# Gated cross-attention followed by a top-1 routed eight-expert feed-forward layer

A Trainium2 kernel in raw Bass, and a series of changes to it. Each change is traced through the code, then its result is given.

The kernel works on 2 x 1024 tokens of width 256 in 16 tiles, with five engine programs ordered only by semaphores. `steps` runs the attention as a software pipeline: steps 0 to 7 and 16 to 19 are unrolled with integer `s`, and steps 8 to 15 run in a `Fori` where `s` is symbolic. Pool scatters each row, with its routing data, into `rowbuf` by expert, and the vector engine then builds the tables that say which expert each feed-forward tile uses. Expert weights pass through `stage` in 16 pieces (`w1` and `w2` of eight experts); the scalar engine writes a piece's high fp16 part into `WALL` and counts `w_hi`, and the vector engine writes its low part and counts `w_lo`. `fsteps` pipelines the feed-forward tiles, with matmuls that read `WALL` through `part_of`, and scatters the results to `out`.

## The inputs

The reference program's inputs, by name, type and shape:

~~~text
x: float32 [2, 1024, 256]
ctx_1024: float32 [2, 77, 256]
fside_BxS2_0: float32 [2, 77]
g_xattn: float32 [1]
g_ffn: float32 [1]
L0_xattn_Wq: float32 [256, 1024]
L0_xattn_Wk: float32 [256, 1024]
L0_xattn_Wv: float32 [256, 1024]
L0_xattn_Wo: float32 [1024, 256]
L0_ffn_wr: float32 [256, 8]
L0_ffn_br: float32 [8]
L0_ffn_w1: float32 [8, 256, 1024]
L0_ffn_b1: float32 [8, 1024]
L0_ffn_w2: float32 [8, 1024, 256]
L0_ffn_b2: float32 [8, 256]
~~~

## The kernel

This version passes the check below. Parts that the changes do not touch are left out, as marked.

~~~python
import concourse.bass as bass
from concourse import mybir
from contextlib import ExitStack
F32 = mybir.dt.float32
F16 = mybir.dt.float16
BF16 = mybir.dt.bfloat16
I32 = mybir.dt.int32
U32 = mybir.dt.uint32
ALU = mybir.AluOpType
ACT = mybir.ActivationFunctionType
X_AXIS = mybir.AxisListType.X
P = 128
EPS = 1e-5
def gated_cross_attention_then_routed_ffn(nc, x, ctx_in, ind, g_attn, g_ffn, wq, wk, wv, wo,
                                          wr, br, w1, b1, w2, b2, out):
    B, NQ, D = x.shape
    KEYS = ctx_in.shape[1]
    HD = 64
    H = wq.shape[1] // HD
    NE, _, F = w1.shape
    DK = D // P
    FC = F // P
    PAIRS = H // 2
    HK = H * KEYS
    KC = -(-HK // P)
    HKP = KC * P
    T = B * NQ // P
    assert B == 2 and D == 256 and T == 16 and F == 1024 and NE == 8
    HPB = 512 // KEYS
    BANKS = [(h0, min(HPB, H - h0)) for h0 in range(0, H, HPB)]
    NB = len(BANKS)
    PPB = HPB // 2
    SC_A = 64.0
    SC_P = 1024.0
    SC_VW = 16.0
    SC_W1 = 64.0
    SC_W2 = 256.0
    NTOK = B * NQ
    CAP = NTOK + P
    NT = (NTOK + NE * (P - 1)) // P
    ROWS = 4
    RW = D + 4
    PAD_ID = 4095.0
    rowbuf = nc.dram_tensor("rowbuf", (NE * CAP + P, RW), F32, kind="Internal").ap()
    PK = 2 * KEYS
    spans = [[(a, c * P - a * PK) for a in range(PAIRS) if -P < c * P - a * PK < PK] for c in range(KC)]
    OFF = -min(o for chunk in spans for _, o in chunk)
    WID = OFF + P + max(o for chunk in spans for _, o in chunk)
    outf = out.rearrange("b n d -> (b n) d")
    FLAG = 5
    ctx = ExitStack()
    with ctx:
        def sb(name, shape, dt):
            return ctx.enter_context(nc.sbuf_tensor(name, shape, dt))
        def sem(name):
            return ctx.enter_context(nc.semaphore(name))
        WE = 2 * F
        WALL = sb("WALL", [P, NE, 4, WE], F16)
        wflat = WALL[:, :, :, :].rearrange("p e q n -> p (e q n)")
        EXP = 4 * WE
        def early(expert, n, off=0):
            a = expert * EXP + 2 * off
            return wflat[:, a:a + 2 * n].bitcast(F32)
        NBD = PAIRS * B * 2 * KEYS
# ... lines 65 to 133 left out
        kj = sb("kj", [P, NT], F32)
        vj = sb("vj", [P, NT], F32)
        etab = sb("etab", [P, NT], I32)
        rtab = sb("rtab", [P, NT], I32)
        ptab = sb("ptab", [P, NE], I32)
        ppos = sb("ppos", [P, NE], I32)
        lane = sb("lane", [P, 1], F32)
        GROUP = 4
        DIGITS = GROUP + 2
        QP = -(-(NT + FLAG) // GROUP)
        assert NE ** DIGITS < 2 ** 24
        epad = sb("epad", [P, GROUP * QP + DIGITS], F32)
        qacc = sb("qacc", [P, 2, QP], F32)
        qtab = sb("qtab", [P, QP], I32)
        sc1 = ctx.enter_context(nc.sbuf_tensor("padrow", [P, RW], F32))
        inner = ExitStack()
        def sbi(name, shape, dt):
            return inner.enter_context(nc.sbuf_tensor(name, shape, dt))
# ... lines 152 to 165 left out
        xnf = sbi("xnf", [P, 2, D], F32)
        fxh = sbi("fxh", [P, 2, DK, P], F16)
        fxl = sbi("fxl", [P, 2, DK, P], F16)
        hid = sbi("hid", [P, 2, FC, P], F32)
        hh = sbi("hh", [P, 2, FC, P], F16)
        hl = sbi("hl", [P, 2, FC, P], F16)
        yb = sbi("yb", [P, D], F32)
        yt = sbi("yt", [P, D], F32)
        yo = sbi("yo", [P, 2, D], F32)
        inner.close()
        ps = [ctx.enter_context(nc.psum_tensor(f"ps{i}", [P, 512], F32)) for i in range(8)]
        S = ps[0:NB]
        PT = ps[3:6]
        O = ps[6]
        R = ps[7]
        RT, RS, RP = R[:, 0:D], R[:, D:D + NE], O[:, D:D + NE]
        CPB = 4
        PTB = [(c0, min(CPB, KC - c0)) for c0 in range(0, KC, CPB)]
        ld_ctx, ld_wk, ld_wv, ld_wq, ld_wo = (sem(n) for n in ("ld_ctx", "ld_wk", "ld_wv", "ld_wq", "ld_wo"))
        ld_x = [sem("ld_x0"), sem("ld_x1")]
        ld_small = sem("ld_small")
        ld_b1 = sem("ld_b1")
        consts = sem("consts")
        passed = sem("passed")
        const_id = sem("const_id")
# ... lines 191 to 243 left out
        pad0 = sem("pad0")
        padded = sem("padded")
        pool_padded = sem("pool_padded")
        ld_b2 = sem("ld_b2")
        tab = sem("tab")
        tabs_ok = sem("tabs_ok")
        n_ok = sem("n_ok")
        ld_ra = [sem("ld_ra0"), sem("ld_ra1")]
        ld_rb = [sem("ld_rb0"), sem("ld_rb1")]
        f_xn = sem("f_xn")
        f_xt = sem("f_xt")
        f_xh = sem("f_xh")
        f_xl = sem("f_xl")
        f_h = sem("f_h")
        f_ge = sem("f_ge")
        f_hh = sem("f_hh")
        f_hl = sem("f_hl")
        f_y = sem("f_y")
        f_t1 = sem("f_t1")
        f_t2 = sem("f_t2")
        f_yo = sem("f_yo")
        f_id = sem("f_id")
        f_sc = [sem("f_sc0"), sem("f_sc1")]
        block = ctx.enter_context(nc.Block())
        NCONSTS = 13
        def wait(eng, s, v):
            if not isinstance(v, int) or v > 0:
                eng.wait_ge(s, v)
        def wait_apart(eng, s, v):
            wait(eng, s, v)
            eng.sem_inc(passed, 1)
        LAG = 4
        PEEL = 8
        def steps(eng, body):
            for s in range(PEEL):
                body(s, s % ROWS)
            with eng.Fori(PEEL // ROWS, T // ROWS) as q:
                for r in range(ROWS):
                    body(ROWS * q + r, r)
            for s in range(T, T + LAG):
                body(s, s % ROWS)
        VWF = KC // 2
        VW_STEPS = {0: range(0, 3), 1: range(3, VWF)}
        def vw_parts(s):
            return [(B - 1, i, i, ps[6 + i % 2]) for i in VW_STEPS.get(s, ())] if isinstance(s, int) else []
        def vw_at(i, b):
            return [v[:, b, 2 * i:2 * i + 2, :].rearrange("p c d -> p (c d)") for v in (vwh, vwl)]
        def has(s, lag):
            return not isinstance(s, int) or 0 <= s - lag < T
        FPEEL = 12
        def fsteps(eng, body):
            for s in range(FPEEL):
                body(s, s % GROUP)
            with eng.Fori(FPEEL // GROUP, NT // GROUP) as q:
                for r in range(GROUP):
                    body(GROUP * q + r, r)
            for s in range(NT - NT % GROUP, NT + FLAG):
                body(s, s % GROUP)
        PAD_SPLIT = (3, 6)
        FIRST = 4
        def fhas(s, lag):
            return not isinstance(s, int) or 0 <= s - lag < NT
        NP = 2 * NE
        AT_STEP = {1: 0, 2: 1, 3: 2, 4: 3, 16: 4, 17: 5, 18: 6, 19: 7}
        BETWEEN = range(len(AT_STEP), len(AT_STEP) + 0)
        AT_FSTEP = {p - BETWEEN.stop + 3: p for p in range(BETWEEN.stop, NP)}
        assert max(AT_FSTEP) < FPEEL
        def load_piece(p):
            if p >= 2:
                nc.sync.wait_ge(w_hi, p - 1)
                nc.sync.wait_ge(w_lo, p - 1)
            if p % 2 == 0:
                src, dst = w1[p // 2].rearrange("(k p) n -> p k n", p=P), stage[:, 0, :].rearrange(
                    "p (k n) -> p k n", k=DK)
            else:
                src, dst = w2[p // 2].rearrange("(c p) d -> p c d", p=P), stage[:, 1, :].rearrange(
                    "p (c d) -> p c d", c=FC)
            nc.sync.dma_start(dst, src).then_inc(w_in[p % 2], 16)
        def halves(p):
            place = WALL[:, p // 2, 2 * (p % 2):2 * (p % 2) + 2, :].rearrange("p q n -> p (q n)")
            if p % 2 == 0:
                return place[:, 0:WE], place[:, WE:2 * WE], stage[:, 0, :]
            place = place.rearrange("p (c q d) -> p c q d", q=2, d=D)
            return place[:, :, 0, :], place[:, :, 1, :], stage[:, 1, :].rearrange("p (c d) -> p c d", d=D)
        def high_of_piece(p):
            nc.scalar.wait_ge(w_in[p % 2], 16 * (p // 2 + 1))
            hi, _, src = halves(p)
            nc.scalar.activation(hi, src, ACT.Copy, scale=(SC_W1, SC_W2)[p % 2]).then_inc(w_hi, 1)
        def low_of_piece(p):
            nc.vector.wait_ge(w_hi, p + 1)
            hi, lo, src = halves(p)
            nc.vector.scalar_tensor_tensor(lo, src, (SC_W1, SC_W2)[p % 2], hi, ALU.mult, ALU.subtract)\
                .then_inc(w_lo, 1)
        fills = [("ctxT", 0, "D")]
        fills += [("k", g, "D") for g in range(NB)]
        fills += [("wqT", g, "AD"[g % 2]) for g in range(4)]
        fills += [("b1", 0, "D")]
        fills += [("a", (b, k, g), "D") for b in range(B) for k in range(DK) for g in range(NB)]
        fills += [("v", g, "D") for g in range(NB)]
# ... lines 343 to 358 left out
        def emptied(eng, n):
            who, v = released[n]
            eng.wait_ge(act_out if who == "A" else dve_out, v)
        def all_emptied(eng, kind):
            for who in "AD":
                v = max([released[n][1] for n in of_kind[kind] if released[n][0] == who], default=0)
                if v:
                    eng.wait_ge(act_out if who == "A" else dve_out, v)
        @block.sync
        def _(sp):
            sp.dma_start(ctx_s[:, :, :], ctx_in.rearrange("b k d -> k b d")).then_inc(ld_ctx, 16)
            sp.dma_start(wk_s, wk.rearrange("(k p) n -> p k n", p=P)).then_inc(ld_wk, 16)
            xv = x.rearrange("b (n p) d -> p n b d", p=P)
            xa = xall.rearrange("p (n b) d -> p n b d", b=B)
            sp.dma_start(wq_s, wq.rearrange("(k p) n -> p k n", p=P)).then_inc(ld_wq, 16)
            for i in range(2):
                for b in range(B):
                    sp.dma_start(xa[:, i * T // 4:(i + 1) * T // 4, b, :],
                                 xv[:, i * T // 4:(i + 1) * T // 4, b, :]).then_inc(ld_x[i], 16)
            sp.dma_start(wv_s, wv.rearrange("(k p) n -> p k n", p=P)).then_inc(ld_wv, 16)
            sp.dma_start(wo_s, wo.rearrange("(a p) d -> p a d", p=P)).then_inc(ld_wo, 16)
            sp.wait_ge(filled, len(fills))
            for p in range(BETWEEN.start):
                load_piece(p)
            sp.wait_ge(pad0, 1)
            sp.dma_start(rowbuf[NE * CAP:NE * CAP + P, :], sc1[:, :]).then_inc(padded, 16)
            sp.wait_ge(tabs_ok, 1)
            with sp.Fori(0, PAD_SPLIT[0]) as e:
                r = sp.value_load(ptab[0:1, bass.ds(e, 1)], min_val=0, max_val=NE * CAP)
                sp.dma_start(rowbuf[bass.ds(r, P), :], sc1[:, :]).then_inc(padded, 16)
            for p in BETWEEN:
                load_piece(p)
            sp.wait_ge(padded, 16 * (PAD_SPLIT[1] + 1))
            sp.wait_ge(pool_padded, 16 * (NE - PAD_SPLIT[1]))
            for i in range(ROWS):
                sp.wait_ge(row_free[i], 16 * (T // ROWS))
            def load_rows(t, buf, sems):
                r = sp.value_load(rtab[0:1, bass.ds(t, 1)], min_val=0, max_val=NE * CAP)
                sp.dma_start(buf, rowbuf[bass.ds(r, P), :]).then_inc(sems, 16)
            for t in range(FIRST):
                wait(sp, f_xn, t - 1)
                load_rows(t, ra[:, t % 2, :], ld_ra[t % 2])
            sp.wait_ge(s_pv, T)
            sp.dma_start(b2t[:, :, :].rearrange("p e d -> p (e d)"),
                         b2.rearrange("e d -> (e d)").unsqueeze(0).to_broadcast([P, NE * D])).then_inc(ld_b2, 16)
            for p in range(BETWEEN.stop, BETWEEN.stop + 2):
                load_piece(p)
            def fbody(s, quad):
                par = quad % 2
                if not isinstance(s, int) or FIRST <= s + 1 < NT:
                    wait(sp, f_xn, s)
                    load_rows(s + 1, ra[:, 1 - par, :], ld_ra[1 - par])
                if fhas(s, 4):
                    t = s - 4
                    wait(sp, f_yo, t - 1)
                    wait(sp, f_id, t - 1)
                    load_rows(t, rb[:, par, :], ld_rb[par])
                if isinstance(s, int) and s in AT_FSTEP and AT_FSTEP[s] + 2 < NP:
                    load_piece(AT_FSTEP[s] + 2)
            fsteps(sp, fbody)
        @block.gpsimd
        def _(pool):
# ... lines 421 to 431 left out
            pool.memset(seen[:, :], 0.0).then_inc(consts, 1)
            pool.memset(nhalf[:, :], -0.5).then_inc(consts, 1)
            pool.memset(epad[:, :], 0.0).then_inc(consts, 1)
            iota = lambda dst, pattern, base, cm: pool.iota(
# ... lines 436 to 458 left out
            def body(s, quad):
                par = quad % 2
                if has(s, 3):
                    pool.wait_ge(s_ve, s - 3 + 1)
                    pool.tensor_tensor(row[:, (quad + 1) % ROWS, D:D + 1], ve2[:, :], nhalf[:, 0:1], ALU.pow).then_inc(s_rs, 1)
                if has(s, 0):
                    pool.wait_ge(s_rz, s + 1)
                    pv = probs[:, par, 0:HK].rearrange("p (h k) -> p h k", h=H)
                    pool.tensor_tensor(pv, pv, rz[:, par, :].unsqueeze(2).to_broadcast([P, H, KEYS]),
                                       ALU.mult).then_inc(s_nm, 1)
                if has(s, 4):
                    wait_apart(pool, s_po, s - 4 + 1)
                    pool.indirect_dma_start(rowbuf[:, :], bass.IndirectOffsetOnAxis(pos[:, quad, :], 0),
                                            row[:, quad, :], None).then_inc(row_free[quad], 16)
            steps(pool, body)
            pool.wait_ge(tabs_ok, 1)
            for e in range(PAD_SPLIT[1], NE):
                pool.indirect_dma_start(rowbuf[:, :], bass.IndirectOffsetOnAxis(ppos[:, e:e + 1], 0),
                                        sc1[:, :], None).then_inc(pool_padded, 16)
            def fbody(s, quad):
                par = quad % 2
                if fhas(s, 2):
                    t = s - 2
                    pool.wait_ge(f_hh, t + 1)
                    wait(pool, f_y, t - 1)
                    pool.tensor_tensor(hl[:, par, :, :], hid[:, par, :, :], hh[:, par, :, :],
                                       ALU.subtract).then_inc(f_hl, 1)
                if fhas(s, 5):
                    pool.wait_ge(f_id, s - 5 + 1)
                    pool.wait_ge(f_yo, s - 5 + 1)
                    pool.sem_inc(passed, 1)
                    pool.indirect_dma_start(outf[:, :], bass.IndirectOffsetOnAxis(ids[:, 1 - par, :], 0),
                                            yo[:, 1 - par, :], None, bounds_check=NTOK - 1,
                                            oob_is_err=False).then_inc(f_sc[1 - par], 16)
# ... lines 493 to 496 left out
        def _(act):
# ... lines 498 to 506 left out
            for n, (kind, arg, who) in enumerate(fills):
# ... lines 508 to 510 left out
                elif kind == "wqT" and who == "A":
                    act.wait_ge(filled, n + 1)
                    act.activation(wqT[:, 2 * arg:2 * arg + 2, :].rearrange("p a d -> p (a d)"),
                                   bank[:, :], ACT.Copy).then_inc(act_out, 1)
                elif kind == "a":
                    b, k, g = arg
                    h0, nh = BANKS[g]
                    act.wait_ge(filled, n + 1)
                    act.activation(ah[:, b, k, h0 * KEYS:(h0 + nh) * KEYS], bank[:, 0:nh * KEYS],
                                   ACT.Copy, scale=SC_A / HD ** 0.5).then_inc(hi_done, 1)
                elif kind == "x":
                    act.wait_ge(filled, n + 1)
                    act.activation(xth[:, :, 2 * arg * P:(2 * arg + 2) * P],
                                   bank[:, :].rearrange("p (k m) -> p k m", k=DK), ACT.Copy).then_inc(hi_done, 1)
                elif kind == "vw":
                    b, i = arg
                    act.wait_ge(filled, n + 1)
                    act.activation(vwh[:, b, 2 * i:2 * i + 2, :].rearrange("p c d -> p (c d)"), bank[:, :],
                                   ACT.Copy).then_inc(hi_done, 1)
                for half, at in enumerate(LN1_AT):
                    if n == at:
                        act.wait_ge(ln1_nr, half + 1)
                        for t in range(half * T // 2, (half + 1) * T // 2):
                            act.activation(xn[:, t, :], xall[:, t, :], ACT.Identity, bias=nmr1[:, t:t + 1],
                                           scale=rstd1[:, t:t + 1]).then_inc(ln1_xn, 1)
            def body(s, quad):
                par = quad % 2
                if has(s, 0):
                    wait(act, s_pt, NB * (s - 1))
                    wait(act, s_rz, s - 1)
                    for g, (h0, nh) in enumerate(BANKS):
# ... lines 542 to 548 left out
                        for b, i, n, bank in vw_parts(s)[g:(g + 1 if g < NB - 1 else VWF)]:
                            act.wait_ge(vw_full, n + 1)
                            act.activation(vw_at(i, b)[0], bank[:, :], ACT.Copy).then_inc(vw_hi, 1)
                if has(s, 2):
                    t = s - 2
# ... lines 554 to 557 left out
                    else:
                        src = x[bt, bass.ds((t - bt) * (P // 2), P), :]
                    act.dma_start(xr[:, par, :], src).then_inc(ld_xr[par], 16)
                if has(s, 1):
                    t = s - 1
                    wait(act, s_pv, t - 1)
                    for g, (c0, n) in enumerate(PTB):
                        act.wait_ge(s_pt, NB * t + g + 1)
                        act.activation(pth[:, 1 - par, c0:c0 + n, :].rearrange("p c m -> p (c m)"),
                                       PT[g][:, 0:n * P], ACT.Copy, scale=SC_P).then_inc(s_ph, 1)
                if isinstance(s, int) and s in AT_STEP and s < T:
                    high_of_piece(AT_STEP[s])
                if has(s, 3):
                    act.wait_ge(s_t2, s - 3 + 1)
                    wait(act, s_ro, s - 3)
                    act.activation(xt2[:, :, :].rearrange("p k m -> p (k m)"), RT, ACT.Copy).then_inc(s_tc, 1)
                if isinstance(s, int) and s in AT_STEP and s >= T:
                    if s == T:
                        act.wait_ge(s_sc, NB * T)
                        act.wait_ge(s_pt, NB * T)
                    high_of_piece(AT_STEP[s])
            steps(act, body)
            act.wait_ge(pad0, 1)
            act.wait_ge(tabs_ok, 1)
            with act.Fori(*PAD_SPLIT) as e:
                r = act.value_load(ptab[0:1, bass.ds(e, 1)], min_val=0, max_val=NE * CAP)
                act.dma_start(rowbuf[bass.ds(r, P), :], sc1[:, :]).then_inc(padded, 16)
            for p in BETWEEN:
                high_of_piece(p)
            def fbody(s, quad):
                par = quad % 2
                if fhas(s, 1):
                    t = s - 1
                    act.wait_ge(f_xt, t + 1)
                    wait(act, f_h, 2 * (t - 1))
                    act.activation(fxh[:, 1 - par, :, :].rearrange("p k m -> p (k m)"), ps[1 - par][:, 0:D],
                                   ACT.Copy).then_inc(f_xh, 1)
                if fhas(s, 2):
                    t = s - 2
                    e = act.value_load(etab[0:1, bass.ds(t, 1)], min_val=0, max_val=NE - 1)
                    wait(act, f_hl, t - 1)
                    for g in range(2):
                        act.wait_ge(f_h, 2 * t + g + 1)
                        for c in range(FC // 2):
                            cc = g * FC // 2 + c
                            ins = act.activation(hid[:, par, cc, :], ps[2 + 2 * par + g][:, c * P:(c + 1) * P],
                                                 ACT.Gelu, bias=b1c[:, bass.ds(e * FC + cc, 1)],
                                                 scale=1.0 / SC_W1)
                        ins.then_inc(f_ge, 1)
                if isinstance(s, int) and s in AT_FSTEP:
                    high_of_piece(AT_FSTEP[s])
            fsteps(act, fbody)
        @block.tensor
        def _(pe):
            pe.wait_ge(consts, NCONSTS)
            for n, (kind, arg, who) in enumerate(fills):
# ... lines 614 to 616 left out
                if kind == "ctxT":
                    pe.wait_ge(ld_ctx, 16)
                    for k in range(DK):
                        for b in range(B):
                            c = (k * B + b) * KEYS
                            ins = pe.transpose(bank[:, c:c + KEYS], ctx_s[:, b, k * P:(k + 1) * P],
                                               ident[0:KEYS, 0:KEYS])
                elif kind in "kv":
                    if arg == 0:
                        emptied(pe, of_kind["ctxT"][0])
                        pe.wait_ge(ld_wk if kind == "k" else ld_wv, 16)
                    w = wk_s if kind == "k" else wv_s
                    pairs = range(arg * PPB, min((arg + 1) * PPB, PAIRS))
                    for i, a in enumerate(pairs):
                        for k in range(DK):
                            ins = pe.matmul(bank[:, i * B * KEYS:(i + 1) * B * KEYS],
                                            w[:, k, a * P:(a + 1) * P], ctxT[:, k, :],
                                            start=(k == 0), stop=(k == DK - 1))
                elif kind == "wqT":
                    if arg == 0:
                        pe.wait_ge(ld_wq, 16)
                    for i in range(2):
                        for k in range(DK):
# ... lines 640 to 659 left out
                elif kind == "vw":
                    b, a = arg
                    if n == of_kind["vw"][0]:
                        all_emptied(pe, "v")
                        pe.wait_ge(ld_wo, 16)
                    for j in range(2):
                        chunk = spans[2 * a + j]
# ... lines 667 to 672 left out
            def router(s):
                if has(s, 4):
                    t = s - 4
                    pe.wait_ge(s_tc, t + 1)
                    for k in range(DK):
                        ins = pe.matmul(RS, xt2[:, k, :], wr_s[:, k, :], start=(k == 0), stop=(k == DK - 1))
                    ins.then_inc(s_ro, 1)
            def body(s, quad):
# ... lines 681 to 726 left out
                if has(s, 4):
                    t = s - 4
                    pe.wait_ge(s_oh, t + 1)
                    pe.matmul(RP, upper[:, :], onehot[:, :], start=True, stop=False)
                    pe.matmul(RP, ones[:, :], seen[:, :], start=False, stop=True).then_inc(s_px, 1)
                if has(s, 3):
                    t = s - 3
# ... lines 734 to 738 left out
            pe.wait_ge(s_ct, T)
            pe.matmul(RP, ones[:, :], seen[:, :], start=True, stop=True).then_inc(n_ok, 1)
            pe.wait_ge(tabs_ok, 1)
            packed = [None]
            def part_of(e, at, n):
                return wflat[:, at:at + (NE - 1) * EXP + n][:, bass.ds(e * EXP, n)]
            def fbody(s, quad):
                par = quad % 2
                if quad == 0:
                    group = s // GROUP
                    packed[0] = pe.value_load(qtab[0:1, bass.ds(group, 1)], min_val=0,
                                              max_val=NE ** DIGITS - 1)
                def e_of(digit):
                    return packed[0] // NE ** digit % NE
                if fhas(s, 1):
                    t = s - 1
                    pe.wait_ge(f_xn, t + 1)
                    wait(pe, f_xl, t - 1)
                    for k in range(DK):
                        ins = pe.transpose(ps[1 - par][:, k * P:(k + 1) * P], xnf[:, 1 - par, k * P:(k + 1) * P],
                                           ident[:, :])
                    ins.then_inc(f_xt, 1)
                if fhas(s, 4):
                    t = s - 4
                    e_out = e_of(quad)
                    if isinstance(s, int) and s < FPEEL:
                        pe.wait_ge(w_lo, 2 * e_out + 2)
                    pe.wait_ge(f_hl, t + 1)
                    wait(pe, f_yo, t - 1)
                if fhas(s, 2):
                    t = s - 2
                    e_in = e_of(2 + quad)
                    if isinstance(s, int) and s < FPEEL:
                        pe.wait_ge(w_lo, 2 * e_in + 1)
                    pe.wait_ge(f_xl, t + 1)
                    wait(pe, f_ge, 2 * (t - 1))
                for c in range(FC):
                    if fhas(s, 2):
                        hb = ps[2 + 2 * par + c // (FC // 2)]
                        dst = hb[:, (c % (FC // 2)) * P:(c % (FC // 2) + 1) * P]
                        for k in range(DK):
                            for i, (q, r) in enumerate(((0, fxh), (0, fxl), (1, fxh))):
                                ins = pe.matmul(dst, part_of(e_in, q * WE + k * F + c * P, P),
                                                r[:, par, k, :],
                                                start=(k == 0 and i == 0), stop=(k == DK - 1 and i == 2))
                        if c % (FC // 2) == FC // 2 - 1:
                            ins.then_inc(f_h, 1)
                    if fhas(s, 4):
                        at = 2 * WE + c * 2 * D
                        wide = (ps[6 + par][:, :], hh[:, par, c, :], 2 * D)
                        narrow = (ps[6 + par][:, 0:D], hl[:, par, c, :], D)
                        for i, (dst, l, n) in enumerate((wide, narrow) if c < FC - 1 else (narrow, wide)):
                            ins = pe.matmul(dst, l, part_of(e_out, at, n), start=(c == 0 and i == 0),
                                            stop=(c == FC - 1 and i == 1))
                        if c == FC - 1:
                            ins.then_inc(f_y, 1)
                if isinstance(s, int) and s == FPEEL - 1:
                    pe.wait_ge(w_lo, NP)
            fsteps(pe, fbody)
        @block.vector
        def _(dve):
# ... lines 800 to 853 left out
            def statistics(half):
                h = slice(half * T // 2, (half + 1) * T // 2)
                dve.wait_ge(ld_x[half], 32)
                for t in range(h.start, h.stop):
                    dve.bn_stats(bst1[:, t, :], xall[:, t, :]).then_inc(ln1_st, 1)
                for t in range(h.start, h.stop):
                    dve.wait_ge(ln1_st, t + 1)
                    dve.bn_aggr(mv[:, t, :], bst1[:, t, :]).then_inc(ln1_mv, 1)
                dve.wait_ge(ln1_mv, h.stop)
                dve.tensor_scalar(rstd1[:, h], mv[:, h, 1], EPS, None, ALU.add).then_inc(ln1_ve, 1)
            def shift(half):
                h = slice(half * T // 2, (half + 1) * T // 2)
                dve.wait_ge(ln1_rs, half + 1)
                dve.scalar_tensor_tensor(nmr1[:, h], mv[:, h, 0], -1.0, rstd1[:, h], ALU.mult, ALU.mult)\
                    .then_inc(ln1_nr, 1)
            statistics(0)
            dve.wait_ge(gate_ok, 1)
            dve.tensor_scalar(vsc[:, :, :].rearrange("p b k -> p (b k)"), ind_b[:, :], gates[:, 2:3], SC_VW,
                              ALU.mult, ALU.mult).then_inc(vsc_ok, 1)
            for i, n in enumerate(of_kind["a"]):
                if i == 2:
# ... lines 875 to 885 left out
            def body(s, quad):
                par = quad % 2
                t3, t4, other, r3 = s - 3, s - 4, 1 - par, (quad + 1) % ROWS
                def largest(g):
                    h0, nh = BANKS[g]
                    dve.wait_ge(s_sc, NB * s + g + 1)
                    dve.tensor_reduce(mx[:, h0:h0 + nh],
                                      S[g][:, 0:nh * KEYS].rearrange("p (h k) -> p h k", k=KEYS),
                                      X_AXIS, ALU.max).then_inc(s_mx, 1)
                def negated(g):
                    h0, nh = BANKS[g]
                    dve.wait_ge(s_mx, NB * s + g + 1)
                    dve.tensor_scalar(nb[:, h0:h0 + nh], mx[:, h0:h0 + nh], -1.0 / SC_A, None, ALU.mult)\
                        .then_inc(s_nb, 1)
# ... lines 900 to 906 left out
                if has(s, 3):
                    dve.wait_ge(s_pv, t3 + 1)
                    dve.wait_ge(ld_xr[other], (t3 - other) * 8 + 16)
                    wait(dve, row_free[r3], (t3 - r3) * (16 // ROWS))
                    dve.scalar_tensor_tensor(row[:, r3, 0:D], O[:, 0:D], 1.0 / (SC_P * SC_VW), xr[:, other, :],
                                             ALU.mult, ALU.add).then_inc(s_x2, 1)
                if has(s, 0):
                    largest(NB - 1)
                if has(s, 4):
                    dve.wait_ge(s_ro, t4 + 1)
                    dve.tensor_tensor(sc8[:, :], RS, br_b[:, :], ALU.add).then_inc(s_sb, 1)
                if has(s, 0):
                    negated(NB - 1)
# ... lines 920 to 925 left out
                if has(s, 3):
                    dve.tensor_scalar(row[:, r3, D + 2:D + 3], row[:, r3, D + 2:D + 3], float(ROWS // B * P), None,
                                      ALU.add).then_inc(ids_ok, 1)
                if has(s, 4):
                    dve.wait_ge(s_ix, t4 + 1)
# ... lines 931 to 941 left out
                if has(s, 3):
                    dve.wait_ge(s_ag, t3 + 1)
                    dve.tensor_scalar(ve2[:, :], mv2[:, 1:2], EPS, None, ALU.add).then_inc(s_ve, 1)
                if has(s, 3):
                    dve.wait_ge(s_rs, t3 + 1)
                    dve.scalar_tensor_tensor(row[:, r3, D + 1:D + 2], mv2[:, 0:1], -1.0, row[:, r3, D:D + 1],
                                             ALU.mult, ALU.mult).then_inc(s_nr, 1)
                    wait(dve, s_t2, t3)
                    dve.wait_ge(s_nr, t3 + 1)
                    dve.tensor_scalar(xn2[:, :], row[:, r3, 0:D], row[:, r3, D:D + 1], row[:, r3, D + 1:D + 2],
                                      ALU.mult, ALU.add).then_inc(s_xn, 1)
                if isinstance(s, int) and s - 1 in AT_STEP and s < T:
                    low_of_piece(AT_STEP[s - 1])
                for b, i, n, bank in vw_parts(s):
                    dve.wait_ge(vw_hi, n + 1)
                    hi, lo = vw_at(i, b)
                    dve.tensor_tensor(lo, bank[:, :], hi, ALU.subtract).then_inc(vw_lo, 1)
                if has(s, 0):
                    dve.wait_ge(s_ex, NB * (s + 1))
                    dve.reciprocal(rz[:, par, :], z[:, par, :]).then_inc(s_rz, 1)
                if has(s, 4):
                    dve.wait_ge(s_px, t4 + 1)
                    dve.tensor_tensor_reduce(junk8[:, :], onehot[:, :], RP, 1.0, 0.0, ALU.mult, ALU.add,
                                             rank[:, :]).then_inc(s_rk, 1)
                    dve.tensor_tensor(seen[:, :], seen[:, :], onehot[:, :], ALU.add).then_inc(s_ct, 1)
                    dve.wait_ge(s_rk, t4 + 1)
                    dve.scalar_tensor_tensor(pos[:, quad, :], idxf[:, :], float(CAP), rank[:, :],
                                             ALU.mult, ALU.add).then_inc(s_po, 1)
                if has(s, 1):
                    t = s - 1
                    for g, (c0, n) in enumerate(PTB):
                        dve.wait_ge(s_ph, NB * t + g + 1)
                        dve.scalar_tensor_tensor(ptl[:, other, c0:c0 + n, :].rearrange("p c m -> p (c m)"),
                                                 PT[g][:, 0:n * P], SC_P,
                                                 pth[:, other, c0:c0 + n, :].rearrange("p c m -> p (c m)"),
                                                 ALU.mult, ALU.subtract).then_inc(s_pl, 1)
                if isinstance(s, int) and s - 1 in AT_STEP and T < s < T + LAG - 1:
                    low_of_piece(AT_STEP[s - 1])
            steps(dve, body)
            tabn = [0]
            def link(ins):
                tabn[0] += 1
                ins.then_inc(tab, 1)
                dve.wait_ge(tab, tabn[0])
            dve.wait_ge(n_ok, 1)
            v = lambda t, a, b: t[:, 0:a * b].rearrange("p (a b) -> p a b", a=a)
            link(dve.tensor_tensor(v(tA, NE, T), RP.unsqueeze(2).to_broadcast([P, NE, T]), k128[:, :, :],
                                   ALU.is_gt))
            dve.tensor_tensor(ptab[:, :], RP, ecap[:, :], ALU.add)
            dve.scalar_tensor_tensor(ppos[:, :], RP, lane[:, 0:1], ecap[:, :], ALU.add, ALU.add)
            link(dve.tensor_reduce(nt_e[:, :], v(tA, NE, T), X_AXIS, ALU.add))
            link(dve.tensor_tensor(v(tA, NE, NE), nt_e[:, :].unsqueeze(1).to_broadcast([P, NE, NE]),
                                   incl[:, :, :], ALU.mult))
            link(dve.tensor_reduce(cum_e[:, :], v(tA, NE, NE), X_AXIS, ALU.add))
            link(dve.tensor_tensor(v(tA, NT, NE), cum_e[:, :].unsqueeze(1).to_broadcast([P, NT, NE]),
                                   jrow[:, :, :], ALU.is_le))
# ... lines 998 to 1012 left out
            link(dve.scalar_tensor_tensor(rtab[:, :], ej[:, :], float(CAP), kj[:, :], ALU.mult, ALU.add))
            dve.memset(junk8[:, 0:1], 0.0).then_inc(tabs_ok, 1)
            for p in (AT_STEP[T + LAG - 2], AT_STEP[T + LAG - 1], *BETWEEN):
                low_of_piece(p)
            def fbody(s, quad):
                par = quad % 2
                if fhas(s, 0):
                    wait(dve, f_xt, s - 1)
                    dve.wait_ge(ld_ra[par], (s - par) * 8 + 16)
                    dve.tensor_scalar(xnf[:, par, :], ra[:, par, 0:D], ra[:, par, D:D + 1], ra[:, par, D + 1:D + 2],
                                      ALU.mult, ALU.add).then_inc(f_xn, 1)
                if fhas(s, 5):
                    t, other = s - 5, 1 - par
                    e = dve.value_load(etab[0:1, bass.ds(t, 1)], min_val=0, max_val=NE - 1)
                    dve.wait_ge(f_y, t + 1)
                    if isinstance(s, int) and t == 0:
                        dve.wait_ge(ld_b2, 16)
                    wait(dve, f_yo, t)
                    dve.scalar_tensor_tensor(yb[:, :], ps[6 + other][:, D:2 * D], 1.0 / SC_W2,
                                             b2t[:, :, :].rearrange("p e d -> p (e d)")[:, bass.ds(e * D, D)],
                                             ALU.mult, ALU.add).then_inc(f_t1, 1)
                    dve.wait_ge(ld_rb[other], (t - other) * 8 + 16)
                    wait(dve, f_sc[other], (t - other) * 8)
                    dve.tensor_copy(ids[:, other, :], rb[:, other, D + 2:D + 3]).then_inc(f_id, 1)
                    dve.wait_ge(f_t1, t + 1)
                    dve.scalar_tensor_tensor(yt[:, :], ps[6 + other][:, 0:D], 1.0 / SC_W2, yb[:, :],
                                             ALU.mult, ALU.add).then_inc(f_t2, 1)
                    dve.wait_ge(f_t2, t + 1)
                    dve.scalar_tensor_tensor(yo[:, other, :], yt[:, :], gates[:, 3:4], rb[:, other, 0:D],
                                             ALU.mult, ALU.add).then_inc(f_yo, 1)
                if fhas(s, 1):
                    t = s - 1
                    dve.wait_ge(f_xh, t + 1)
                    dve.tensor_tensor(fxl[:, 1 - par, :, :].rearrange("p k m -> p (k m)"), ps[1 - par][:, 0:D],
                                      fxh[:, 1 - par, :, :].rearrange("p k m -> p (k m)"),
                                      ALU.subtract).then_inc(f_xl, 1)
                if fhas(s, 2):
                    t = s - 2
                    dve.wait_ge(f_ge, 2 * (t + 1))
                    wait(dve, f_y, t - 1)
                    dve.tensor_copy(hh[:, par, :, :], hid[:, par, :, :]).then_inc(f_hh, 1)
                if isinstance(s, int) and s in AT_FSTEP:
                    low_of_piece(AT_FSTEP[s])
            fsteps(dve, fbody)
_INS = ['x', 'ctx_1024', 'fside_BxS2_0', 'g_xattn', 'g_ffn', 'L0_xattn_Wq', 'L0_xattn_Wk', 'L0_xattn_Wv',
        'L0_xattn_Wo', 'L0_ffn_wr', 'L0_ffn_br', 'L0_ffn_w1', 'L0_ffn_b1', 'L0_ffn_w2', 'L0_ffn_b2']
_OUTS = [((2, 1024, 256), 'float32')]
def kernel(**inputs):
# ... lines 1061 to 1066 left out
    for name in _INS:
        a = _np.ascontiguousarray(inputs[name])
        arrays[f"in_{name}_dram"] = a
        args.append(nc.dram_tensor(f"in_{name}_dram", a.shape, _mybir.dt.from_np(a.dtype), kind="ExternalInput").ap())
    for i, (shape, dtype) in enumerate(_OUTS):
        dt = _mybir.dt.from_np(_np.dtype(dtype))
        args.append(nc.dram_tensor(f"out_{i}_dram", shape, dt, kind="ExternalOutput").ap())
# ... lines 1074 to 1078 left out
~~~

## The check

Each version is built for the chip and then run in the instruction-level simulator with its race detector on. The run must end, and the outputs must be finite and agree with the reference within bounds. A version can fail by a data race (a PSUM bank conflict among them), a semaphore race, a deadlock, NaN or inf, wrong values, a read of memory that it has not written, or a refusal by the build. The simulator fills memory that was never written with NaN and refuses most reads of bytes that still belong to an earlier tile.

## Change 1, to the kernel above

~~~diff
--- before.py
+++ after.py
@@ -137,6 +137,7 @@
         rtab = sb("rtab", [P, NT], I32)
         ptab = sb("ptab", [P, NE], I32)
         ppos = sb("ppos", [P, NE], I32)
+        gelu_at = sb("gelu_at", [P, 1], F32)
         lane = sb("lane", [P, 1], F32)
         GROUP = 4
         DIGITS = GROUP + 2
@@ -247,6 +248,7 @@
         ld_b2 = sem("ld_b2")
         tab = sem("tab")
         tabs_ok = sem("tabs_ok")
+        pads_ok = sem("pads_ok")
         n_ok = sem("n_ok")
         ld_ra = [sem("ld_ra0"), sem("ld_ra1")]
         ld_rb = [sem("ld_rb0"), sem("ld_rb1")]
@@ -304,7 +306,8 @@
         def fhas(s, lag):
             return not isinstance(s, int) or 0 <= s - lag < NT
         NP = 2 * NE
-        AT_STEP = {1: 0, 2: 1, 3: 2, 4: 3, 16: 4, 17: 5, 18: 6, 19: 7}
+        AT_STEP = {1: 0, 2: 1, 3: 2, 5: 3, 16: 4, 17: 5, 18: 6, 19: 7}
+        LOW_AT = {2: (0, 0, 1), 3: (1, 0, 1), 4: (2, 0, 2), 5: (2, 1, 2), 6: (3, 0, 2), 7: (3, 1, 2)}
         BETWEEN = range(len(AT_STEP), len(AT_STEP) + 0)
         AT_FSTEP = {p - BETWEEN.stop + 3: p for p in range(BETWEEN.stop, NP)}
         assert max(AT_FSTEP) < FPEEL
@@ -329,11 +332,14 @@
             nc.scalar.wait_ge(w_in[p % 2], 16 * (p // 2 + 1))
             hi, _, src = halves(p)
             nc.scalar.activation(hi, src, ACT.Copy, scale=(SC_W1, SC_W2)[p % 2]).then_inc(w_hi, 1)
-        def low_of_piece(p):
+        def low_of_piece(p, part=0, parts=1):
             nc.vector.wait_ge(w_hi, p + 1)
             hi, lo, src = halves(p)
-            nc.vector.scalar_tensor_tensor(lo, src, (SC_W1, SC_W2)[p % 2], hi, ALU.mult, ALU.subtract)\
-                .then_inc(w_lo, 1)
+            n = src.shape[1] // parts
+            hi, lo, src = (v[:, part * n:(part + 1) * n] for v in (hi, lo, src))
+            ins = nc.vector.scalar_tensor_tensor(lo, src, (SC_W1, SC_W2)[p % 2], hi, ALU.mult, ALU.subtract)
+            if part == parts - 1:
+                ins.then_inc(w_lo, 1)
         fills = [("ctxT", 0, "D")]
         fills += [("k", g, "D") for g in range(NB)]
         fills += [("wqT", g, "AD"[g % 2]) for g in range(4)]
@@ -367,7 +373,8 @@
         @block.sync
         def _(sp):
             sp.dma_start(ctx_s[:, :, :], ctx_in.rearrange("b k d -> k b d")).then_inc(ld_ctx, 16)
-            sp.dma_start(wk_s, wk.rearrange("(k p) n -> p k n", p=P)).then_inc(ld_wk, 16)
+            for g in (slice(0, PPB * P), slice(PPB * P, H * HD)):
+                sp.dma_start(wk_s[:, :, g], wk.rearrange("(k p) n -> p k n", p=P)[:, :, g]).then_inc(ld_wk, 16)
             xv = x.rearrange("b (n p) d -> p n b d", p=P)
             xa = xall.rearrange("p (n b) d -> p n b d", b=B)
             sp.dma_start(wq_s, wq.rearrange("(k p) n -> p k n", p=P)).then_inc(ld_wq, 16)
@@ -382,13 +389,14 @@
                 load_piece(p)
             sp.wait_ge(pad0, 1)
             sp.dma_start(rowbuf[NE * CAP:NE * CAP + P, :], sc1[:, :]).then_inc(padded, 16)
-            sp.wait_ge(tabs_ok, 1)
+            sp.wait_ge(pads_ok, 1)
             with sp.Fori(0, PAD_SPLIT[0]) as e:
                 r = sp.value_load(ptab[0:1, bass.ds(e, 1)], min_val=0, max_val=NE * CAP)
                 sp.dma_start(rowbuf[bass.ds(r, P), :], sc1[:, :]).then_inc(padded, 16)
             for p in BETWEEN:
                 load_piece(p)
             sp.wait_ge(padded, 16 * (PAD_SPLIT[1] + 1))
+            sp.wait_ge(tabs_ok, 1)
             sp.wait_ge(pool_padded, 16 * (NE - PAD_SPLIT[1]))
             for i in range(ROWS):
                 sp.wait_ge(row_free[i], 16 * (T // ROWS))
@@ -471,7 +479,7 @@
                     pool.indirect_dma_start(rowbuf[:, :], bass.IndirectOffsetOnAxis(pos[:, quad, :], 0),
                                             row[:, quad, :], None).then_inc(row_free[quad], 16)
             steps(pool, body)
-            pool.wait_ge(tabs_ok, 1)
+            pool.wait_ge(pads_ok, 2)
             for e in range(PAD_SPLIT[1], NE):
                 pool.indirect_dma_start(rowbuf[:, :], bass.IndirectOffsetOnAxis(ppos[:, e:e + 1], 0),
                                         sc1[:, :], None).then_inc(pool_padded, 16)
@@ -578,10 +586,12 @@
                     high_of_piece(AT_STEP[s])
             steps(act, body)
             act.wait_ge(pad0, 1)
-            act.wait_ge(tabs_ok, 1)
+            act.wait_ge(pads_ok, 1)
             with act.Fori(*PAD_SPLIT) as e:
                 r = act.value_load(ptab[0:1, bass.ds(e, 1)], min_val=0, max_val=NE * CAP)
                 act.dma_start(rowbuf[bass.ds(r, P), :], sc1[:, :]).then_inc(padded, 16)
+            act.activation(gelu_at[:, :], nhalf[:, 0:1], ACT.Gelu)
+            act.wait_ge(tabs_ok, 1)
             for p in BETWEEN:
                 high_of_piece(p)
             def fbody(s, quad):
@@ -625,6 +635,8 @@
                     if arg == 0:
                         emptied(pe, of_kind["ctxT"][0])
                         pe.wait_ge(ld_wk if kind == "k" else ld_wv, 16)
+                    elif kind == "k":
+                        pe.wait_ge(ld_wk, 32)
                     w = wk_s if kind == "k" else wv_s
                     pairs = range(arg * PPB, min((arg + 1) * PPB, PAIRS))
                     for i, a in enumerate(pairs):
@@ -950,8 +962,8 @@
                     dve.wait_ge(s_nr, t3 + 1)
                     dve.tensor_scalar(xn2[:, :], row[:, r3, 0:D], row[:, r3, D:D + 1], row[:, r3, D + 1:D + 2],
                                       ALU.mult, ALU.add).then_inc(s_xn, 1)
-                if isinstance(s, int) and s - 1 in AT_STEP and s < T:
-                    low_of_piece(AT_STEP[s - 1])
+                if isinstance(s, int) and s in LOW_AT:
+                    low_of_piece(*LOW_AT[s])
                 for b, i, n, bank in vw_parts(s):
                     dve.wait_ge(vw_hi, n + 1)
                     hi, lo = vw_at(i, b)
@@ -985,10 +997,11 @@
                 dve.wait_ge(tab, tabn[0])
             dve.wait_ge(n_ok, 1)
             v = lambda t, a, b: t[:, 0:a * b].rearrange("p (a b) -> p a b", a=a)
+            dve.tensor_tensor(ptab[:, :], RP, ecap[:, :], ALU.add).then_inc(pads_ok, 1)
+            dve.scalar_tensor_tensor(ppos[:, :], RP, lane[:, 0:1], ecap[:, :], ALU.add, ALU.add)\
+                .then_inc(pads_ok, 1)
             link(dve.tensor_tensor(v(tA, NE, T), RP.unsqueeze(2).to_broadcast([P, NE, T]), k128[:, :, :],
                                    ALU.is_gt))
-            dve.tensor_tensor(ptab[:, :], RP, ecap[:, :], ALU.add)
-            dve.scalar_tensor_tensor(ppos[:, :], RP, lane[:, 0:1], ecap[:, :], ALU.add, ALU.add)
             link(dve.tensor_reduce(nt_e[:, :], v(tA, NE, T), X_AXIS, ALU.add))
             link(dve.tensor_tensor(v(tA, NE, NE), nt_e[:, :].unsqueeze(1).to_broadcast([P, NE, NE]),
                                    incl[:, :, :], ALU.mult))
~~~

The change loads `wk` as two DMAs, converts some weight pieces' low parts in halves, announces `ptab` and `ppos` early through `pads_ok`, and adds a small Gelu activation. Two things are to be checked: whether `ld_wk` at 16 guarantees that the first column slice of `wk_s` has landed, and whether `w_lo` rises only after both halves of a split piece are written.

The loop over `(slice(0, PPB * P), slice(PPB * P, H * HD))` issues two DMAs from SP with no wait between them, and each ends in `.then_inc(ld_wk, 16)`. On PE the first `k` fill waits for `ld_wk` at 16 and then reads `w[:, k, a * P:(a + 1) * P]` for the pairs of the first slice; later `k` fills wait for 32.

The Trainium skill's page "DMA: Bandwidth & Descriptors" says that a DMA's 16 is made of single increments from engines that finish independently, so two DMAs in flight on one semaphore can fill each other's count. Ten increments from the first slice and six from the second also make 16, with six engines' share of the first slice still missing. The wait for 16 therefore identifies neither DMA. This is a semaphore race on `ld_wk`, and a chip can meet it too.

For a split piece, only the call with `part == parts - 1` carries `.then_inc(w_lo, 1)`. The halves of pieces 2 and 3 are issued in order, at steps 4, 5 and 6, 7, on VectorE's strict FIFO queue, so `w_lo` rises once per piece. That place holds.

Verdict: it fails with a semaphore race.

Result: the version failed with a semaphore race.

~~~text
SemaphoreRace: PE (I-3190) waits for semaphore $101 ld_wk >= 16, which can be met by SP (I-53) (incremented it to 16) and also by SP (I-54) (incremented it to 32): on hardware the wait may pass after either.
~~~

## Change 2, to the kernel above

~~~diff
--- before.py
+++ after.py
@@ -169,7 +169,6 @@
         hid = sbi("hid", [P, 2, FC, P], F32)
         hh = sbi("hh", [P, 2, FC, P], F16)
         hl = sbi("hl", [P, 2, FC, P], F16)
-        yb = sbi("yb", [P, D], F32)
         yt = sbi("yt", [P, D], F32)
         yo = sbi("yo", [P, 2, D], F32)
         inner.close()
@@ -304,9 +303,9 @@
         def fhas(s, lag):
             return not isinstance(s, int) or 0 <= s - lag < NT
         NP = 2 * NE
-        AT_STEP = {1: 0, 2: 1, 3: 2, 4: 3, 16: 4, 17: 5, 18: 6, 19: 7}
-        BETWEEN = range(len(AT_STEP), len(AT_STEP) + 0)
-        AT_FSTEP = {p - BETWEEN.stop + 3: p for p in range(BETWEEN.stop, NP)}
+        AT_STEP = {1: 0, 2: 1, 3: 2, 16: 3, 17: 4, 18: 5, 19: 6}
+        BETWEEN = range(len(AT_STEP), len(AT_STEP) + 1)
+        AT_FSTEP = {p - BETWEEN.stop + 2: p for p in range(BETWEEN.stop, NP)}
         assert max(AT_FSTEP) < FPEEL
         def load_piece(p):
             if p >= 2:
@@ -319,21 +318,15 @@
                 src, dst = w2[p // 2].rearrange("(c p) d -> p c d", p=P), stage[:, 1, :].rearrange(
                     "p (c d) -> p c d", c=FC)
             nc.sync.dma_start(dst, src).then_inc(w_in[p % 2], 16)
-        def halves(p):
-            place = WALL[:, p // 2, 2 * (p % 2):2 * (p % 2) + 2, :].rearrange("p q n -> p (q n)")
-            if p % 2 == 0:
-                return place[:, 0:WE], place[:, WE:2 * WE], stage[:, 0, :]
-            place = place.rearrange("p (c q d) -> p c q d", q=2, d=D)
-            return place[:, :, 0, :], place[:, :, 1, :], stage[:, 1, :].rearrange("p (c d) -> p c d", d=D)
         def high_of_piece(p):
             nc.scalar.wait_ge(w_in[p % 2], 16 * (p // 2 + 1))
-            hi, _, src = halves(p)
-            nc.scalar.activation(hi, src, ACT.Copy, scale=(SC_W1, SC_W2)[p % 2]).then_inc(w_hi, 1)
+            nc.scalar.activation(WALL[:, p // 2, 2 * (p % 2), :], stage[:, p % 2, :], ACT.Copy,
+                                 scale=(SC_W1, SC_W2)[p % 2]).then_inc(w_hi, 1)
         def low_of_piece(p):
             nc.vector.wait_ge(w_hi, p + 1)
-            hi, lo, src = halves(p)
-            nc.vector.scalar_tensor_tensor(lo, src, (SC_W1, SC_W2)[p % 2], hi, ALU.mult, ALU.subtract)\
-                .then_inc(w_lo, 1)
+            nc.vector.scalar_tensor_tensor(WALL[:, p // 2, 2 * (p % 2) + 1, :], stage[:, p % 2, :],
+                                           (SC_W1, SC_W2)[p % 2], WALL[:, p // 2, 2 * (p % 2), :],
+                                           ALU.mult, ALU.subtract).then_inc(w_lo, 1)
         fills = [("ctxT", 0, "D")]
         fills += [("k", g, "D") for g in range(NB)]
         fills += [("wqT", g, "AD"[g % 2]) for g in range(4)]
@@ -784,12 +777,10 @@
                         if c % (FC // 2) == FC // 2 - 1:
                             ins.then_inc(f_h, 1)
                     if fhas(s, 4):
-                        at = 2 * WE + c * 2 * D
-                        wide = (ps[6 + par][:, :], hh[:, par, c, :], 2 * D)
-                        narrow = (ps[6 + par][:, 0:D], hl[:, par, c, :], D)
-                        for i, (dst, l, n) in enumerate((wide, narrow) if c < FC - 1 else (narrow, wide)):
-                            ins = pe.matmul(dst, l, part_of(e_out, at, n), start=(c == 0 and i == 0),
-                                            stop=(c == FC - 1 and i == 1))
+                        for i, (l, q) in enumerate(((hh, 2), (hh, 3), (hl, 2))):
+                            ins = pe.matmul(ps[6 + par][:, 0:D], l[:, par, c, :],
+                                            part_of(e_out, q * WE + c * D, D),
+                                            start=(c == 0 and i == 0), stop=(c == FC - 1 and i == 2))
                         if c == FC - 1:
                             ins.then_inc(f_y, 1)
                 if isinstance(s, int) and s == FPEEL - 1:
@@ -1028,16 +1019,13 @@
                     if isinstance(s, int) and t == 0:
                         dve.wait_ge(ld_b2, 16)
                     wait(dve, f_yo, t)
-                    dve.scalar_tensor_tensor(yb[:, :], ps[6 + other][:, D:2 * D], 1.0 / SC_W2,
+                    dve.scalar_tensor_tensor(yt[:, :], ps[6 + other][:, 0:D], 1.0 / SC_W2,
                                              b2t[:, :, :].rearrange("p e d -> p (e d)")[:, bass.ds(e * D, D)],
                                              ALU.mult, ALU.add).then_inc(f_t1, 1)
                     dve.wait_ge(ld_rb[other], (t - other) * 8 + 16)
                     wait(dve, f_sc[other], (t - other) * 8)
                     dve.tensor_copy(ids[:, other, :], rb[:, other, D + 2:D + 3]).then_inc(f_id, 1)
                     dve.wait_ge(f_t1, t + 1)
-                    dve.scalar_tensor_tensor(yt[:, :], ps[6 + other][:, 0:D], 1.0 / SC_W2, yb[:, :],
-                                             ALU.mult, ALU.add).then_inc(f_t2, 1)
-                    dve.wait_ge(f_t2, t + 1)
                     dve.scalar_tensor_tensor(yo[:, other, :], yt[:, :], gates[:, 3:4], rb[:, other, 0:D],
                                              ALU.mult, ALU.add).then_inc(f_yo, 1)
                 if fhas(s, 1):
~~~

The change stores the high and low parts of `w2` in separate `WALL` slots, accumulates three matmuls into one `D`-wide output without `yb`, and reschedules the pieces. Two things are to be checked: whether the `part_of` offsets for `e_out` match where both halves are written, and whether every piece gets one high and one low conversion in an order `load_piece` can wait on.

`WALL[:, p // 2, 2 * (p % 2), :]` puts the high part of an odd piece in slot 2 of its expert, and the low part goes to slot 3. In `wflat` those begin at `2 * WE` and `3 * WE` past `e * EXP`, and `stage[:, 1, :]` holds chunk `c` at `c * D`. PE reads `q * WE + c * D` with `q` 2, 3, 2, paired with `hh`, `hh`, `hl`. The offsets match. All 24 matmuls accumulate into columns `0:D`, `start` falls on the first alone, and `yt` reads those columns after `f_y`. The next write of `yt` waits for `f_yo` at `t`.

`AT_STEP` holds pieces 0 to 6, `BETWEEN` is `range(7, 8)`, and `AT_FSTEP` maps steps 2 to 9 to pieces 8 to 15. The scalar engine converts 0, 1, 2 at steps 1 to 3, 3 to 6 at steps 16 to 19, then 7, then 8 to 15. The vector engine takes 0, 1, 2 at steps 2 to 4, 3 and 4 at steps 17 and 18, then 5, 6, 7 after the tables, then 8 to 15. Both counts reach 16 in piece order, so `p - 1` in `load_piece(p)` means pieces 0 to `p - 2`.

Verdict: it passes the check.

Result: the version passed the check.

## Change 3, on top of change 2

~~~diff
--- before.py
+++ after.py
@@ -303,9 +303,9 @@
         def fhas(s, lag):
             return not isinstance(s, int) or 0 <= s - lag < NT
         NP = 2 * NE
-        AT_STEP = {1: 0, 2: 1, 3: 2, 16: 3, 17: 4, 18: 5, 19: 6}
-        BETWEEN = range(len(AT_STEP), len(AT_STEP) + 1)
-        AT_FSTEP = {p - BETWEEN.stop + 2: p for p in range(BETWEEN.stop, NP)}
+        AT_STEP = {1: 0, 2: 1, 3: 2, 7: 3, 16: 4, 17: 5, 18: 6, 19: 7}
+        BETWEEN = range(len(AT_STEP), len(AT_STEP) + 0)
+        AT_FSTEP = {p - BETWEEN.stop + 3: p for p in range(BETWEEN.stop, NP)}
         assert max(AT_FSTEP) < FPEEL
         def load_piece(p):
             if p >= 2:
~~~

The change moves piece 3 to step 7 in `AT_STEP`, shifts the following pieces by one, empties `BETWEEN` and starts `AT_FSTEP` at step 3. Two things are to be checked: whether every piece given to `high_of_piece` also reaches `low_of_piece` under the vector body's conditions on `s`, and whether piece 3's part of `WALL` is free when it is written at its new step.

`PEEL = 8` makes steps 0 to 7 integers, and the `Fori` presents steps 8 to 15 as symbolic. Piece 3 sits at step 7, so the scalar engine runs `high_of_piece(3)`. The vector engine converts it where `s - 1 in AT_STEP`, which is `s` = 8, and there `isinstance(s, int)` is false. Later calls take pieces 4 and 5 at steps 17 and 18, then 6 and 7, then 8 to 15. `low_of_piece(3)` is never issued, and slot 3 of expert 1 never receives its low part.

Piece 3's area is free by step 7: the kernel above writes high values across slots 2 and 3 of expert 1 at step 4.

The waits hide the gap. PE awaits `w_lo` at `2 * e_out + 2` = 4 for expert 1, and pieces 0, 1, 2 and 4 supply four. Its `q` = 3 matmul then reads unconverted bytes. `early` lays F32 buffers over `WALL`, and fragments of such words with all fp16 exponent bits set are NaN or inf; bytes never written are filled with NaN. A second fault, `w_lo` ending at 15 against `pe.wait_ge(w_lo, NP)`, stands after step 11's matmuls; expert 1's first tile, if its index is 7 or less, meets the NaN first.

Verdict: it produces NaN or inf.

Result: the version produced NaN or inf.

~~~text
NonfiniteError: WALL has 220 nan elements, 0.67138671875%
~~~

## Change 4, on top of change 2

~~~diff
--- before.py
+++ after.py
@@ -303,9 +303,9 @@
         def fhas(s, lag):
             return not isinstance(s, int) or 0 <= s - lag < NT
         NP = 2 * NE
-        AT_STEP = {1: 0, 2: 1, 3: 2, 16: 3, 17: 4, 18: 5, 19: 6}
-        BETWEEN = range(len(AT_STEP), len(AT_STEP) + 1)
-        AT_FSTEP = {p - BETWEEN.stop + 2: p for p in range(BETWEEN.stop, NP)}
+        AT_STEP = {1: 0, 2: 1, 3: 2, 15: 3, 16: 4, 17: 5, 18: 6, 19: 7}
+        BETWEEN = range(len(AT_STEP), len(AT_STEP) + 0)
+        AT_FSTEP = {p - BETWEEN.stop + 3: p for p in range(BETWEEN.stop, NP)}
         assert max(AT_FSTEP) < FPEEL
         def load_piece(p):
             if p >= 2:
~~~

The change moves piece 3 to step 15 in `AT_STEP`, shifts the following pieces by one, empties `BETWEEN` and starts `AT_FSTEP` at step 3. Two things are to be checked: whether `steps` presents step 15 in a form that lets both `high_of_piece` and `low_of_piece` run for piece 3, and whether `w_hi` and `w_lo` reach every count that `load_piece` and the tensor engine await.

`eng.Fori(PEEL // ROWS, T // ROWS)` covers steps 8 to 15 with `s = ROWS * q + r`, which is not an integer, so the scalar engine's test `isinstance(s, int) and s in AT_STEP` never sees 15. On the vector engine piece 3 belongs to `s` = 16, where `s < T` fails and so does `T < s`. Neither `high_of_piece(3)` nor `low_of_piece(3)` is issued.

After step 4 `w_hi` and `w_lo` both stand at 3, from pieces 0 to 2. SP loads pieces 3 and 4, whose waits need at most 3. At step 16 the scalar engine converts piece 4, and `w_hi` becomes 4. `load_piece(5)` has its `w_hi` of 4 but waits for `w_lo` at 4. The next low conversion is piece 4 at vector step 17, which waits for `w_hi` at `p + 1` = 5. The next high conversion is piece 5 at scalar step 17, which waits for `w_in[1]` at 48. Pieces 1 and 3 gave 32, and the missing 16 come from `load_piece(5)`.

The circle runs SP, vector, scalar, SP. PE stops behind it, since step 18's one-hot never comes from the vector engine.

Verdict: it deadlocks.

Result: the version deadlocked.

~~~text
DeadlockException: Deadlock detected!
simulate(): machine quiescent with 30 timeline(s) still parked — deadlock:
  core 0 I-12588: parked on SemWait { wait: SyncWait { sync_type: semaphore, id: 168, ant_name: Some("w_hi"), wait_mode: sem_ge_imm, wait_value: Some(5), wait_reg: None }, receive_overhead_ns: 7 }
  core 0 I-12591: parked on DeviceAcquire { device: Engine { engine: DVE, component: WAIT_STAGE }, role: OTHER, parts: DeviceParts { mask: 65535, mode: 0 } }
  core 0 I-1717: parked on SemWait { wait: SyncWait { sync_type: semaphore, id: 167, ant_name: Some("w_in1"), wait_mode: sem_ge_imm, wait_value: Some(48), wait_reg: None }, receive_overhead_ns: 8 }
  core 0 I-1719: parked on DeviceAcquire { device: Engine { engine: Activation, component: WAIT_STAGE }, role: OTHER, parts: DeviceParts { mask: 65535, mode: 0 } }
[cut]
~~~
